# A change to a kernel

A Trainium2 kernel in Tile. Each change is traced through the code before it is run; then its result is given, and at the end why.

## The inputs

The reference program's inputs, by name, type and shape:

~~~text
x: float32 [8, 2048, 64]
adj: float32 [2048, 2048]
L0_gnn_H: float32 [2048, 64]
L0_gnn_W: float32 [64, 64]
L0_gnn_W_ind: float32 [64, 64]
L0_gnn_a_node: float32 [64]
L0_gnn_a_gn: float32 [64]
L0_gnn_a_ge: float32 [64]
L0_gnn_fcW: float32 [64, 128]
L0_gnn_fcb: float32 [128]
L0_gnn_av: float32 [128]
L1_gnn_W: float32 [64, 64]
L2_gnn_node_embeddings: float32 [2048, 16]
L2_gnn_weights_pool: float32 [16, 4, 64, 64]
L2_gnn_bias_pool: float32 [16, 64]
L3_gnn_intervention_value: float32 [1, 64]
L3_gnn_W1: float32 [64, 128]
L3_gnn_b1: float32 [64]
L3_gnn_W2: float32 [64, 64]
L3_gnn_b2: float32 [64]
~~~

## The kernel

This version passes the check below. Parts that the changes do not touch are left out, as marked.

~~~python
from contextlib import ExitStack
import concourse.bass as bass
import concourse.tile as tile
from concourse import mybir
from concourse.masks import make_identity, make_upper_triangular
from concourse._compat import with_exitstack
F32 = mybir.dt.float32
F32R = mybir.dt.float32r
BF16 = mybir.dt.bfloat16
I32 = mybir.dt.int32
U32 = mybir.dt.uint32
U8 = mybir.dt.uint8
# ... lines 13 to 15 left out
PSUM = bass.MemoryType.PSUM
# ... lines 17 to 49 left out
):
    nc = tc.nc
    B, N, F = out.shape
    E = h_nt.shape[2]
    D = emb.shape[1]
    P = 128
    NT = N // P
    NP = B // 2
    C = 512
    NCH = N // C
    JT = C // P
    BF = B * F
    assert 2 * F == P and 2 * E == P and B == 8 and N % C == 0 and BF == C
    const = ctx.enter_context(tc.tile_pool(name="const", bufs=1))
    dram = ctx.enter_context(tc.tile_pool(name="dram", bufs=1, space=DRAM))
    adj_pool = ctx.enter_context(tc.tile_pool(name="adj", bufs=1, side="right"))
# ... lines 66 to 113 left out
    def split(pool, src, tag, bufs, shape, eng=nc.vector, pin=False):
# ... lines 115 to 118 left out
        kept(eng.tensor_tensor(lo, src, hi.bitcast(F32) if eng is nc.gpsimd else hi, ALU.subtract))
        return hi, lo
    def mm(*args, **kw):
        tc.keep_in_program_order(nc.tensor.matmul(*args, **kw))
    def transpose(dst, src):
        tc.keep_in_program_order(nc.tensor.transpose(dst, src, ident))
    ident = const.tile([P, P], F32, name="ident")
    make_identity(nc, ident)
    ident_r = const.tile([P, P], F32R, name="ident_r")
    nc.vector.tensor_copy(ident_r, ident)
    ones = const.tile([P, P], F32, name="ones")
    nc.vector.memset(ones, 1.0)
    neg_half = const.tile([P, 32], F32, name="neg_half")
    nc.vector.memset(neg_half, -0.5)
    dinv = const.tile([P, NT], F32, name="dinv")
    fcav = const.tile([P, 2, 2, P], F32, name="fcav")
    flat = fcav.rearrange("p i b f -> p (i b f)")
    fc2, bd_ind, av2 = flat[:, 0:P], flat[:, P:2 * P], flat[:, 2 * P:2 * P + F]
    fcb_col, av_col = flat[:, 2 * P + F:2 * P + F + 1], flat[:, 2 * P + F + 1:2 * P + F + 2]
    age = flat[:, 2 * P + F + 2:2 * P + 2 * F + 2]
    MIX = 2 * P + 2 * F + 2
    wrong = const.tile([P, 7], F32, name="wrong")
    nc.vector.memset(wrong, 0.0)
    va_scope = ExitStack()
    va = va_scope.enter_context(tc.tile_pool(name="va", bufs=1))
    hy_scope = ExitStack()
    hy = hy_scope.enter_context(tc.tile_pool(name="hy", bufs=1))
    tab2 = hy.tile([P, C], F32R, name="tab2")
    ts2 = hy.tile([P, 16], F32R, name="ts2")
    order = hy.tile([P, NT], U32, name="order")
    def staged(name):
        return va.tile([P, JT, P], F32, tag="x", name=name, bufs=2)
    def load_adj(t, g):
        tc.keep_in_program_order(nc.gpsimd.dma_start(adj[t][g], adj_t[t * P:(t + 1) * P, cols(g, N // 2)]))
    def adj_c(t, c):
        return adj[t][c // 2][:, cols(c % 2)]
    def onto_diagonal(t, eng, op):
        block = adj_c(t, t // JT)[:, cols(t % JT, P)]
        eng.tensor_tensor(block, block.bitcast(F32), ident, op)
    ones_r = hy.tile([P, P], F32R, name="ones_r")
    nc.vector.tensor_copy(ones_r, ones)
    number = hy.tile([P, 12], F32, name="number")
    for i in range(12):
        nc.gpsimd.memset(number[:, i:i + 1], -1.0 - i)
    deg4 = hy.tile([P, C], F32, name="deg4")
    HROW = BF + 8 + E
    hs_hbm = dram.tile([N, HROW], F32, name="hs_hbm")
    x1_hbm = [dram.tile([P, NT, P], F32, name=f"x1_hbm{p}") for p in range(NP)]
    x2_hbm = [dram.tile([P, NT, P], F32, name=f"x2_hbm{p}") for p in range(NP - 1)]
    inv_hbm = dram.tile([P, N], F32, name="inv_hbm")
    gs_hbm = dram.tile([N, BF], F32, name="gs_hbm")
    u0_hbm = [dram.tile([P, N], F32, name=f"u0_hbm{p}") for p in range(NP)]
    terms = [dram.tile([NP * P, N], F32, name=f"{name}_hbm") for name in ("xt", "u1", "u2", "u3")]
    xt_hbm, u1_hbm, u2_hbm, u3_hbm = ([a[p * P:(p + 1) * P, :] for p in range(NP)] for a in terms)
    est_hbm = dram.tile([P, N], F32, name="est_hbm")
    adj_hbm = dram.tile([8, P, N], F32, name="adj_hbm")
    wst_hbm = dram.tile([P, F // 2, P], F32, name="wst_hbm")
    y_hbm = dram.tile([N // 256, F, B, 4, F], F32, name="y_hbm")
    xb_hbm = dram.tile([NP, P, NT, P], F32, name="xb_hbm")
    x3_hbm = dram.tile([NP, P, NT, P], F32, name="x3_hbm")
    bias_hbm = dram.tile([P, NT, F], F32, name="bias_hbm")
    XT, XB = 1, NP
    def adj_tile(pool, t):
        return [pool.tile([P, N // 2], F32R, name=f"adj{t}_{g}") for g in range(2)]
    LEND, LENT = 7, 8
    def column_halves(a):
        return [a[:, cols(g, N // 2)] for g in range(2)]
    def lent_tiles():
        tiles = []
        for i in range(2):
            more = adj_pool.tile([P, LENT // 2, N], F32R, tag=f"more{i}", name="adj_more")
            tiles += [column_halves(more[:, k, :]) for k in range(LENT // 2)]
        return tiles
    adj = [adj_tile(adj_pool, t) for t in range(LEND)] + lent_tiles()
    hrows = {}
    def fetch_rows(t):
        if t < NT and t not in hrows:
            hrows[t] = hy.tile([P, HROW], F32, tag="hrow", name="hrow", bufs=4)
            tc.keep_in_program_order(nc.gpsimd.indirect_dma_start(
                out=hrows[t], out_offset=None, in_=hs_hbm[:],
# ... lines 199 to 206 stand in the diff
            nc.scalar.copy(slot[i * E:(i + 1) * E, :], pt)
        one_hot[t] = []
        for s in range(sum(n > t for n in SLOT_TILES)):
            o = hrp.tile([P, P], F32R, tag="o", name="o", bufs=17)
            if t == 0:
                tc.keep_in_program_order(
                    nc.vector.tensor_scalar(o, slot, float(s + 1), None, op0=ALU.is_equal)
                )
            else:
                far = hy.tile([P, P], BF16, tag="far", name="far", bufs=2)
                nc.scalar.activation(far, slot, AF.Abs, bias=number[:, s:s + 1])
                nc.scalar.activation(o, far, AF.Relu, bias=1.0, scale=-1.0)
            one_hot[t].append(o)
    def load_x(dst, p, c, eng=nc.sync):
        load = eng.dma_start(dst, x_n[p, c])
        if eng is nc.gpsimd:
            tc.keep_in_program_order(load)
    pending = []
    def later(n, f):
        pending.append([n, f])
    soon = []
    def after(n, f, *more):
        soon.append([n, lambda: (f(), after(*more) if more else None)])
    def tick():
        for e in pending + soon:
            e[0] -= 1
        while pending and pending[0][0] <= 0:
            pending.pop(0)[1]()
        for e in [e for e in soon if e[0] <= 0]:
            soon.remove(e)
            e[1]()
    places = {}
    xc, part = {}, {}
    mixed, free = set(), set()
    def fetch(p, c, eng=nc.sync):
        xc[p, c] = staged("xc")
        load_x(xc[p, c], p, c, eng)
    def parts(p, c):
        part[c] = split(va, xc.pop((p, c)), f"v{c}", 1, [P, JT, P], nc.gpsimd, p == 0)
    def products():
        deg1 = hy.tile([P, NT], F32, name="deg1")
        def degrees(g):
            du = pph.tile([P, 2, C], F32, tag="ph", name=f"du{g}", bufs=2)
            for t in range(NT):
                for i in range(2):
                    mm(
                        du[:, i, :], lhsT=ones_r, rhs=adj_c(t, 2 * g + i), start=t == 0, stop=t == NT - 1
                    )
                    yield
            for i in range(2):
                c = 2 * g + i
                r = slice(c * P // NCH, (c + 1) * P // NCH)
                evacuate(deg4[r, :], du[r, i, :])
        def inverses():
            pdc = places["small"]([P, JT, P], "pdc")
            for j in range(JT):
                transpose(pdc[:, j, :], deg4[:, cols(j, P)])
            pdc = pdc.rearrange("p j (c r) -> p c j r", c=NCH)[:, :, :, 0]
            d1 = deg1.rearrange("p (c j) -> p c j", c=NCH)
            nc.vector.tensor_scalar(d1, pdc, 1.0, None, op0=ALU.add)
            nc.gpsimd.tensor_tensor(dinv, deg1, neg_half[:, :NT], ALU.pow)
            nc.vector.tensor_scalar(d1, pdc, 1.0, None, op0=ALU.max)
            nc.vector.reciprocal(deg1, deg1)
            for _ in range(20):
                yield
            for c in range(NCH):
                pt = places["small"]([P, C], "pinv")
                for j in range(JT):
                    k = c * JT + j
                    transpose(pt[:, cols(j, P)], deg1[:, k:k + 1].to_broadcast([P, P]))
# ... lines 277 to 283 stand in the diff
                own = (2 * g, 2 * g + 1)
                ug = pph.tile([P, 2, C], F32, tag="ph", name="ug", bufs=2)
                u = {c: ug[:, c % 2, :] for c in own}
                turning = inverses() if p == 0 and g == 1 else iter(())
                for t in range(NT):
                    for i in range(2):
                        for c in own:
                            mm(
                                u[c], lhsT=part[t // JT][i][:, t % JT, :], rhs=adj_c(t, c),
                                start=t == 0 and i == 0, stop=t == NT - 1 and i == 1,
                            )
                            tick()
                            if t > 1:
                                next(turning, None)
                            yield
                    if p == NP - 1 and g == 1 and t % JT == JT - 1:
                        first_parts(t // JT, free)
                    if p + 1 < NP and t % JT == JT - 1:
                        c = t // JT
                        if g == 1:
                            parts(p + 1, c)
                        if g == 1 and c < 2 or g == 0 and c >= 2:
                            fetch(p + 1, (c + 2) % NCH)
                if p == NP - 1:
                    for t in range(g * NT // 2, (g + 1) * NT // 2):
                        onto_diagonal(t, nc.gpsimd, ALU.add)
                for c in own:
                    ut = va.tile([P, C], F32, tag="ut", name="ut", bufs=2)
                    nc.scalar.copy(ut, u[c])
                    nc.sync.dma_start(u0_hbm[p][:, cols(c)], ut)
                if p == 0 and g == 0:
                    yield from degrees(0)
                    yield from degrees(1)
    def fill(n):
        for _ in range(n):
            if next(filler, None) == "wait":
                tick()
    def first_parts(c, where):
        where.add(c)
        if c in mixed and c in free:
            l1_parts(0, c)
    ph_scope = ExitStack()
    pph = ph_scope.enter_context(tc.tile_pool(name="ph", bufs=1, space=PSUM))
    with tc.tile_pool(name="pa_ps", bufs=1, space=PSUM) as pps:
        pa_scope = ExitStack()
        pa = pa_scope.enter_context(tc.tile_pool(name="pa", bufs=1))
        xs_scope = ExitStack()
        xs = xs_scope.enter_context(tc.tile_pool(name="xs", bufs=1, side="right"))
        seen_x = pa.tile([P, 1], F32, name="seen_x")
        firsts = pa.tile([P, 2 * P + 6], F32, name="firsts")
        w0t, a2 = firsts[0:F, 0:P], firsts[0:F, P:P + 2]
        bd66 = firsts[:, P + 2:].rearrange("p (b f) -> p b f", b=2)
        nc.scalar.dma_start(firsts, first)
        m_n = pa.tile([P, NT, E], F32, name="m_n")
        nc.sync.dma_start(m_n, h_nt)
        m_en = pa.tile([P, 2 * HROW], F32, tag="st", name="m_en", bufs=3)[:, 0:2 * C]
        nc.scalar.dma_start(m_en, h_e2)
        xt = {}
        def fetch_xt(t):
            if t < NT:
                if t % (2 * XB) < XB:
                    xt[t] = xs.tile([P, NP, P], F32, tag="xt", name="xt", bufs=XB)
                else:
                    xt[t] = va.tile([P, NP, P], F32, tag=("v2h", "v2l", "v3h", "v3l")[t % XB], name="xt", bufs=1)
                nc.sync.dma_start(xt[t], x_t[t])
        for t in range(2 * XB):
            fetch_xt(t)
        so_scope = ExitStack()
        so = so_scope.enter_context(tc.tile_pool(name="so", bufs=1))
        tri = so.tile([P, P], BF16, name="tri")
        make_upper_triangular(nc, tri, 1.0, diag=False)
        ones_b = so.tile([P, P], BF16, name="ones_b")
        nc.vector.memset(ones_b, 1.0)
        iota = so.tile([P, P], BF16, name="iota")
        nc.gpsimd.iota(iota, [[1, P]], base=0, channel_multiplier=0, allow_small_or_imprecise_dtypes=True)
        row = so.tile([P, 1], F32, name="row")
        nc.gpsimd.iota(row, [[1, 1]], base=0, channel_multiplier=1, allow_small_or_imprecise_dtypes=True)
        caps = so.tile([P, BINS], F32, name="caps")
        for s in range(BINS):
            nc.gpsimd.memset(caps[:, s:s + 1], float(P * SLOT_TILES[s]) if s < len(SLOT_TILES) else 0.0)
# ... lines 364 to 375 left out
        pw = pps.tile([P, 2], F32, tag="sm", name="pw", bufs=2)
# ... lines 377 to 394 left out
        pr = pps.tile(bins, F32, tag="sm", name="pr", bufs=2)
# ... lines 396 to 407 left out
        pc = pps.tile([P, BINS], F32, tag="sm", name="pc", bufs=2)
# ... lines 409 to 417 left out
        pcm = pcm.rearrange("p k (t e) -> p (k t) e", e=E)
        mt = so.tile([P, 2 * C], BF16, name="mt")
        nc.vector.tensor_scalar(mt, m_en, 0.0, None, op0=ALU.is_gt)
        for t in range(NT // 2):
            for k in range(2):
                r = slice(k * E, (k + 1) * E)
# ... lines 424 to 426 left out
        slot = pa.tile([P, NT, E], BF16, name="slot")
        nc.vector.tensor_tensor(slot, pcm, m_n, ALU.mult)
        def place():
# ... lines 430 to 450 left out
            po = pps.tile([P, 2, NT], F32, tag="sm", name="po", bufs=2)
# ... lines 452 to 464 left out
        seen = pa.tile([P, NT, B, 2], F32, name="seen")
        pagg = pps.tile([P, C], F32, tag="agg", name="pagg", bufs=1)
        G = B // 2
        for t in range(NT):
# ... lines 469 to 487 left out
            lr = pa.tile([P, B], F32, tag="lr", name="lr", bufs=2)
# ... lines 489 to 506 left out
            for k in range(2):
                nc.tensor.matmul(
                    pagg[k * E:(k + 1) * E, 0:G * (F + 1)], lhsT=m_n[:, t, :], rhs=ex[:, k].rearrange("p g c -> p (g c)"),
                    start=t == 0, stop=t == NT - 1,
                )
            if t in paced:
                behind(seen[:, t, 0, 0:1])
                load_adj(paced[t], 0)
            if t in (9, 11):
                parts(0, (t - 9) // 2)
        nc.vector.tensor_reduce(
            wrong[:, 2:3], seen.rearrange("p t b c -> p (t b c)"), AX.X, ALU.max, apply_absolute_value=True
        )
        xs_scope.close()
        adj_end = ctx.enter_context(tc.tile_pool(name="adj_end", bufs=1, side="right"))
        adj += [adj_tile(adj_end, t) for t in range(NT - XT, NT)]
        fetch_rows(0)
        fetch_rows(1)
        for c in (2, 3):
            fetch(0, c)
            parts(0, c)
        for t in range(len(paced) + 5, NT):
            load_adj(t, 0)
        to_load = [(t, 1) for t in range(NT)]
        pa_scope.close()
        hrp_scope = ExitStack()
        hrp = hrp_scope.enter_context(tc.tile_pool(name="hrp", bufs=1))
        ta_scope = ExitStack()
        ta = ta_scope.enter_context(tc.tile_pool(name="ta", bufs=1, side="right"))
        places["small"] = lambda shape, name: pps.tile(shape, F32, tag="sm", name=name, bufs=2)
        filler = products()
        fill(8)
        gv = pagg[:, 0:G * (F + 1)].rearrange("p (g c) -> p g c", c=F + 1)
        den = ta.tile([P, G], F32, name="den")
        nc.vector.tensor_scalar(den, gv[:, :, F], 1.0e-30, None, op0=ALU.max)
        nc.vector.reciprocal(den, den)
        agg = ta.tile([P, G, F], F32, name="agg")
        nc.vector.tensor_tensor(agg, gv[:, :, 0:F], den[:, :, None].to_broadcast([P, G, F]), ALU.mult)
        he = ta.tile([P, G, F], F32, name="he")
        nc.scalar.activation(he, agg, AF.Exp)
        nc.vector.tensor_scalar(he, he, -1.0, None, op0=ALU.add)
        nc.vector.scalar_tensor_tensor(he, agg, 0.0, he, op0=ALU.max, op1=ALU.min)
        pht = pps.tile([P, 2, P], F32, tag="sm", name="pht", bufs=2)
        for q in range(2):
            transpose(pht[:, q, :], he[:, 2 * q:2 * q + 2, :].rearrange("p b f -> p (b f)"))
        fill(4)
        het = ta.tile([P, 2, P], F32, name="het")
        nc.scalar.copy(het, pht)
        tf = ta.tile([P, 2, 2, P], F32, name="tf")
        for b in range(2):
            s = slice(b * F, (b + 1) * F)
            pf = pps.tile([P, 2, P], F32, tag="sm", name="pf", bufs=2)
            mm(pf, lhsT=fc2[s, :], rhs=het[s], start=True, stop=True)
            nc.scalar.activation(tf[:, b], pf, AF.Tanh, bias=fcb_col)
        fill(4)
        tab = ta.tile([P, G, F], F32, name="tab")
        tsm = ta.tile([P, 2, G], F32, name="tsm")
        sc = ta.tile([P, 2, G], F32, name="sc")
        nc.vector.tensor_tensor(tab, agg, age[:, None, :].to_broadcast([P, G, F]), ALU.mult)
        nc.vector.tensor_reduce(sc[:, 0, :], tab, AX.X, ALU.add)
        nc.vector.tensor_scalar(sc[:, 0, :], sc[:, 0, :], CLIP, -CLIP, op0=ALU.min, op1=ALU.max)
        nc.scalar.activation(tsm[:, 0, :], sc[:, 0, :], AF.Exp, scale=-1.0)
        nc.vector.scalar_tensor_tensor(
            tab, agg, 1.0, tsm[:, 0, :, None].to_broadcast([P, G, F]), op0=ALU.add, op1=ALU.mult
        )
        lower, upper = slice(0, E), slice(E, P)
        def stack(dst, src, name, pin):
            kept = tc.keep_in_program_order if pin else lambda i: i
            rounded = ta.tile(list(src.shape), F32R, name=name)
            kept(nc.scalar.copy(dst[lower, 0], src[lower]))
            kept(nc.scalar.copy(rounded[upper], src[upper]))
            kept(nc.scalar.copy(dst[lower, 1], src[upper]))
            kept(nc.vector.tensor_tensor(dst[upper, 0], src[lower], dst[lower, 0], ALU.subtract))
            kept(nc.vector.tensor_tensor(dst[upper, 1], src[upper], rounded[upper], ALU.subtract))
        stack(tab2.rearrange("p (k n) -> p k n", k=2), tab.rearrange("p g f -> p (g f)"), "tabr", False)
        pse = pps.tile([P, 2, 2], F32, tag="sm", name="pse", bufs=2)
        for q in range(2):
            for b in range(2):
                mm(pse[:, q, b:b + 1], lhsT=tf[:, b, q, :], rhs=av_col, start=True, stop=True)
        nc.vector.tensor_scalar(
            sc[:, 1, :], pse.rearrange("p q b -> p (q b)"), CLIP, -CLIP, op0=ALU.min, op1=ALU.max
        )
        nc.scalar.activation(tsm[:, 1, :], sc[:, 1, :], AF.Exp)
        nc.vector.tensor_reduce(
            wrong[:, 3:4], sc.rearrange("p i b -> p (i b)"), AX.X, ALU.max, apply_absolute_value=True
# ... lines 592 to 598 stand in the diff
    mp0 = mix_scope.enter_context(tc.tile_pool(name="mix0", bufs=1, side="right"))
    with ExitStack() as pb_scope:
        pps = pb_scope.enter_context(tc.tile_pool(name="pb_ps", bufs=1, space=PSUM))
        places["small"] = lambda shape, name: pps.tile(shape, F32, tag="mm", name=name, bufs=3)
        pl = pb_scope.enter_context(tc.tile_pool(name="pl", bufs=1))
        def begin(t):
            k = tiles.index(t)
            for ahead in tiles[k + 2:k + 4]:
                fetch_rows(ahead)
            hrow = hrows.pop(t)
# ... lines 609 to 615 stand in the diff
            nc.vector.tensor_tensor(
                R[:, 0:S], ps[:, 0:S, 0, :], hrow[:, None, BF:BF + 8].to_broadcast([P, S, B]), ALU.add
            )
            nc.vector.tensor_reduce(R[:, S], ps[:, 0:S, 1, :].rearrange("p s b -> p b s"), AX.X, ALU.add)
            nc.vector.reciprocal(R[:, 0:S + 1], R[:, 0:S + 1])
            co = pl.tile([P, 12, B], F32, tag="co", name="co", bufs=2)
# ... lines 622 to 633 stand in the diff
                for i, (l, r) in enumerate(((ident_r, both[0]), (ident_r, both[1]), (ohs[s], tab2))):
                    mm(pz, lhsT=l, rhs=r, start=i == 0, stop=i == 2)
                if s == 0 and k + 1 < NT:
                    fill(3)
                    now = begin(tiles[k + 1])
                fill(5)
                for _ in range(2):
# ... lines 641 to 657 stand in the diff
                in_=acc.rearrange("p b f -> p (b f)"), in_offset=None,
            )
    hrp_scope.close()
    hy_scope.close()
    lp_scope = ExitStack()
    lp = lp_scope.enter_context(tc.tile_pool(name="l1", bufs=1))
    mp = mix_scope.enter_context(tc.tile_pool(name="mix", bufs=1, side="right"))
    lps_scope = ExitStack()
    lps = lps_scope.enter_context(tc.tile_pool(name="l1_ps", bufs=1, space=PSUM))
    bd_w1 = on_diagonal(lp.tile([P, P], F32, name="bd_w1"), w1_t)
    w1_m = lp.tile([P, 1], F32, name="w1_m")
    centre(bd_w1, w1_m)
    bp = lp.tile([D, F], F32, name="bp")
    nc.sync.dma_start(bp, b_pool)
    nc.vector.tensor_reduce(w1_m[0:D], bp, AX.X, ALU.add)
    nc.vector.scalar_tensor_tensor(bp, w1_m[0:D].to_broadcast([D, F]), -1.0 / F, bp, op0=ALU.mult, op1=ALU.add)
    def wide(c):
        return slice(c * JT, (c + 1) * JT)
    uts, invs, gts, gns, inds, tts, rs = {}, {}, {}, {}, {}, {}, {}
    xn, done, stored, due = [], [0] * NP, set(), set()
    pin = tc.keep_in_program_order
    def normalized(pool, r, dst, centred, then):
        groups = 2 * JT
        r, dst = grouped(r), grouped(dst)
        wide_r = [P, groups, F]
        var, vare, rstd, mean = (
            pool.tile([P, groups], F32, tag=f"ln_{n}", name=f"ln_{n}", bufs=2) for n in "verm"
        )
        xc = pool.tile(wide_r, F32, tag="ln_c", name="ln_c", bufs=1)
        squares, src = (xc, r) if centred else (r, xc)
        def square():
            if not centred:
                pin(nc.vector.tensor_reduce(mean, r, AX.X, ALU.add))
                pin(nc.vector.scalar_tensor_tensor(
                    xc, mean[:, :, None].to_broadcast(wide_r), -1.0 / F, r, op0=ALU.mult, op1=ALU.add
                ))
            pin(nc.scalar.activation(squares, src, AF.Square))
        def power():
            pin(nc.vector.tensor_reduce(var, squares, AX.X, ALU.add))
            pin(nc.vector.tensor_scalar(vare, var, 1.0 / F, EPS, op0=ALU.mult, op1=ALU.add))
            pin(nc.gpsimd.tensor_tensor(rstd, vare, neg_half[:, :groups], ALU.pow))
        def scale():
            pin(nc.vector.tensor_tensor(dst, src, rstd[:, :, None].to_broadcast(wide_r), ALU.mult))
            then()
        return square, 5, power, 9, scale
    steps = NP * NCH
    def mix_load(i):
        if i < steps:
            p, c = divmod(i, NCH)
            uts[i] = mp0.tile([P, C], F32, tag="ut0", name="ut0", bufs=2)
            nc.sync.dma_start(uts[i], u0_hbm[p][:, cols(c)])
            invs[i] = mp0.tile([P, C], F32, tag="inv0", name="inv0", bufs=2)
            nc.sync.dma_start(invs[i], inv_hbm[:, cols(c)])
    def mix_ind(i):
        pi = lps.tile([P, C], F32, tag="mm", name="pi", bufs=4)
        mm(pi, lhsT=bd_ind, rhs=uts.pop(i), start=True, stop=True)
        inds[i] = mp.tile([P, C], F32, tag="ind", name="ind", bufs=3)
        inv = invs.pop(i)
        after(3, lambda: pin(nc.vector.tensor_tensor(inds[i], pi, inv, ALU.mult)))
    def mix_g(i):
        p, c = divmod(i, NCH)
        gn = mp.tile([P, JT, P], F32, tag="gn", name="gn", bufs=2)
        nc.sync.dma_start(
            gn, gs_hbm.rearrange("(p t) f -> p t f", t=NT)[:, wide(c), p * P:(p + 1) * P]
        )
        gns[i] = gn
        pg = lps.tile([P, C], F32, tag="mm", name="pg", bufs=4)
        for j in range(JT):
            transpose(pg[:, cols(j, P)], gn[:, j, :])
        gts[i] = mp.tile([P, C], F32, tag="gt", name="gt", bufs=2)
        pin(nc.scalar.activation(gts[i], pg, AF.Identity, bias=-1.0))
    def mix_x(i):
        if i < steps:
            rs[i] = mp.tile([P, JT, P], F32, tag="r", name="r", bufs=2)
            load_x(rs[i], *divmod(i, NCH))
    def mix_scores(i):
        t1 = []
        for src in (inds[i], gts[i]):
            for b in range(2):
                s = slice(b * F, (b + 1) * F)
                pf = lps.tile([P, C], F32, tag="mm", name="pf", bufs=4)
# ... lines 739 to 750 left out
        pd = lps.tile([P, C], F32, tag="mm", name="pd", bufs=4)
# ... lines 752 to 761 left out
        pt = lps.tile([P, C], F32, tag="mm", name="pt", bufs=4)
# ... lines 763 to 793 left out
        po = lps.tile([P, JT, P], F32, tag="mm", name="po", bufs=4)
# ... lines 795 to 871 left out
    xnp = ctx.enter_context(tc.tile_pool(name="xnp", bufs=1, side="right"))
# ... lines 873 to 876 left out
    ap_ = ap_scope.enter_context(tc.tile_pool(name="apt", bufs=1))
# ... lines 878 to 894 left out
        pb = lps.tile([P, JT, F], F32, tag="mm", name="pb", bufs=4)
# ... lines 896 to 914 left out
    for _ in filler:
# ... lines 916 to 920 left out
    def apt_tile(c, t):
        s = lps.tile([P, C], F32, tag="mm", name="s", bufs=4)
        mm(s, lhsT=el[:, cols(t, P)], rhs=er[c], start=True, stop=True)
        pt = va.tile([P, C], F32, tag=("v0h", "v0l", "v1h", "v1l")[t % 4], name="pt", bufs=1)
        nc.scalar.activation(pt, s, AF.Exp)
        nc.vector.tensor_scalar(pt, pt, 1.0, None, op0=ALU.max)
        if t == 0:
            accs[c] = lp.tile([P, C], F32, tag="r", name="acc", bufs=2) if c else va.tile([P, C], F32, tag="v2h", name="acc", bufs=1)
# ... lines 929 to 933 left out
        sums = lps.tile([P, C], F32, tag="mm", name="sums", bufs=4)
        mm(sums, lhsT=ones, rhs=accs.pop(c), start=True, stop=True)
# ... lines 936 to 943 left out
    for i, (c, t) in enumerate(order_ct):
        ahead += [apt_tile(*ct) for ct in order_ct[i + 2:i + 3]]
        pt = ahead.pop(0)
        if t == 0:
            ug = [pph.tile([P, 2, C], F32, tag="ph", name="ua", bufs=2) for _ in range(2)]
# ... lines 949 to 980 left out
        pn = lps.tile([P, JT, P], F32, tag="mm", name="pn", bufs=4)
# ... lines 982 to 985 left out
        pt = lps.tile([P, C], F32, tag="mm", name="pt", bufs=4)
# ... lines 987 to 1081 left out
    def centred_raw(k):
# ... lines 1083 to 1089 left out
        def both():
# ... lines 1091 to 1099 left out
        return (
            [lambda i=i: add_up(i) for i in range(4)] + [both] + [lambda r=r: subtract(r) for r in parts_w]
# ... lines 1102 to 1151 left out
    def load_unit(u):
        c, k = divmod(u, 2)
        t = xnp.tile([P, B, Q], F32, tag=f"xn{(3, 0, 1)[u % 3]}", name="xg")
# ... lines 1155 to 1165 left out
        return lps.tile([P, C], F32, tag="mm", name=name, bufs=4)
    def first_h(p, c, h, kept=lambda i: i):
        pt = bank("pt")
# ... lines 1169 to 1187 left out
    for _ in filler:
# ... lines 1189 to 1199 left out
    def form(g, s):
# ... lines 1201 to 1204 left out
        else:
            banks = [wps.tile([P, 2, Q], F32, tag="one", name="pw", bufs=2) for _ in range(2)]
# ... lines 1207 to 1222 left out
    py = {}
    def multiply(g, v):
# ... lines 1225 to 1227 left out
        both = py[v - v % 2]
        for i in range(4):
            for j in range(4):
                n = O4 * j + 4 * v + i
                mm(
                    both[32 * j:32 * (j + 1), v % 2, i], lhsT=xg[2 * c + k][:, n], rhs=w_four[k][:, n],
                    start=k == 0 and i == 0, stop=k == 1 and i == 3,
                )
        if v % 2 and k:
            dst = sums_2[:, c % 2, 4 * v - 4:4 * v + 4, hf * H:(hf + 1) * H]
            src = both.rearrange("p a i m o -> p (a i) m o")
            for m in range(4):
                picks.append(lambda m=m: pick(dst, src[:, :, m, :], m, m == 0))
    def chunk_end(c):
# ... lines 1242 to 1264 left out
        def power(h):
            var, rstd = (l2.tile([P, B], F32, tag=f"ln_{n}", name=f"ln_{n}", bufs=2) for n in "vr")
            pin(nc.vector.tensor_reduce(var, grouped(xs[h]), AX.X, ALU.add))
            pin(nc.vector.tensor_scalar(var, var, 1.0 / F, EPS, op0=ALU.mult, op1=ALU.add))
            pin(nc.gpsimd.tensor_tensor(rstd, var, neg_half[:, :B], ALU.pow))
            stds.append(rstd)
        def scale():
            for h in range(2):
                r, y = stds[h][:, :, None].to_broadcast([P, B, F]), grouped(ys[h])
# ... lines 1274 to 1326 left out
    def return_adj(tiles, eng):
        for t in tiles:
# ... lines 1329 to 1353 left out
        pm = lps.tile([P, 3, P], F32, tag="mm", name="pm", bufs=4)
# ... lines 1355 to 1358 left out
        pm1 = lps.tile([P, 1], F32, tag="mm", name="pm1", bufs=4)
        mm(pm1, lhsT=bd_v, rhs=b2c, start=True, stop=True)
# ... lines 1361 to 1366 left out
        po = lps.tile([P, JT, P], F32, tag="mm", name="po", bufs=4)
# ... lines 1368 to 1408 left out
                pl = lps.tile([1, 1], F32, tag="mm", name="pl", bufs=4)
# ... lines 1410 to 1417 left out
    def opening():
        uo = [pph.tile([P, 2, C], F32, tag="ph", name="u", bufs=2) for _ in range(2)]
# ... lines 1420 to 1423 left out
        def passes(tiles):
            for g in range(2):
                for t in tiles:
# ... lines 1427 to 1437 left out
        for n, _ in enumerate(work):
# ... lines 1439 to 1448 left out
        for n, _ in enumerate(passes([*range(LEND, 12)])):
# ... lines 1450 to 1455 left out
        for n, _ in enumerate(passes([*range(12, NT)])):
# ... lines 1457 to 1549 left out
):
    nc = tc.nc
    B, N, F = x.shape
    E = h_en.shape[0]
    D = emb.shape[1]
    P = 128
    NT = N // P
    NP = B // 2
    C = 512
    NCH = N // C
    JT = C // P
    assert 2 * F == P and 2 * E == P and fc_w.shape[1] == P and B % 2 == 0 and N % C == 0
# ... lines 1562 to 1566 left out
    for b in range(B):
# ... lines 1568 to 1606 left out
    def to_rows(psum, tag, bufs, tiles):
        t = psum.tile([P, C], F32, tag=tag, name=tag, bufs=bufs)
        for j, a in enumerate(tiles):
# ... lines 1610 to 1630 left out
    with ExitStack() as l0:
# ... lines 1632 to 1645 left out
        with ExitStack() as hy:
            keep = hy.enter_context(tc.tile_pool(name="keep", bufs=1))
            h_t, gn_b, c_t, half_ge, neg_ha, one_a = ([] for _ in range(6))
            with tc.tile_pool(name="pre", bufs=1) as pre, tc.tile_pool(
                name="pre_ps", bufs=2, space=PSUM
            ) as pps:
# ... lines 1652 to 1657 left out
                m_ne = pre.tile([P, NT, E], U8, name="m_ne")
                hraw = pre.tile([P, N], F32, tag="lg", name="hraw")
                for b in range(2):
                    nc.scalar.dma_start(hraw[b * E:(b + 1) * E, :], h_en)
                nc.vector.tensor_scalar(m_en, hraw, 0.0, None, op0=ALU.is_gt)
                hraw_n = pre.tile([P, NT, E], F32, tag="cn", name="hraw_n")
                nc.scalar.dma_start(hraw_n, h_ne.rearrange("(t p) e -> p t e", p=P))
                nc.vector.tensor_scalar(m_ne, hraw_n, 0.0, None, op0=ALU.is_gt)
                for p in range(NP):
# ... lines 1667 to 1676 left out
                    for c in range(NCH):
                        tiles = range(c * JT, (c + 1) * JT)
                        pt = to_rows(pps, "tr", 2, [xn[:, p, t, :] for t in tiles])
                        evacuate(x_t[:, cols(c)], pt)
                        ph = pps.tile([P, C], F32, tag="mm", name="ph", bufs=4)
                        nc.tensor.matmul(ph, lhsT=bd_w, rhs=x_t[:, cols(c)], start=True, stop=True)
                        evacuate(ht[:, cols(c)], ph)
                        pn = pps.tile([P, C], F32, tag="mm", name="pn", bufs=4)
                        for j, t in enumerate(tiles):
# ... lines 1686 to 1690 left out
                        pg = pps.tile([P, C], F32, tag="mm", name="pg", bufs=4)
                        nc.tensor.matmul(pg, lhsT=bd_gn, rhs=ht[:, cols(c)], start=True, stop=True)
                        evacuate(gb[:, cols(c)], pg)
                        psc = pps.tile([P, C], F32, tag="mm", name="psc", bufs=4)
# ... lines 1695 to 1706 left out
                    for c in range(NCH):
                        tiles = range(c * JT, (c + 1) * JT)
                        pt = to_rows(pps, "tr", 2, [lg[:, cols(t, P)] for t in tiles])
                        evacuate(al_n[:, c * JT:(c + 1) * JT, :], pt.rearrange("p (t f) -> p t f", f=P))
                    pa = pps.tile([P, P], F32, tag="sm", name="pa")
# ... lines 1712 to 1717 left out
                    pat = pps.tile([P, P], F32, tag="sm", name="pat")
                    nc.tensor.transpose(pat, ag, ident)
                    agg_t = pre.tile([P, E], F32, tag="aggt", name="agg_t")
# ... lines 1721 to 1723 left out
                    hg = keep.tile([P, E], F32, name=f"half_ge{p}")
                    na = keep.tile([P, E], F32, name=f"neg_ha{p}")
                    oa = keep.tile([P, E], F32, name=f"one_a{p}")
# ... lines 1727 to 1729 left out
                    pge = pps.tile([P, E], F32, tag="sm", name="pge")
# ... lines 1731 to 1734 left out
                    he = pre.tile([P, E], F32, tag="he", name="he")
# ... lines 1736 to 1739 left out
                    pf = pps.tile([P, 2, E], F32, tag="sm", name="pf")
                    for b in range(2):
                        nc.tensor.matmul(pf[:, b, :], lhsT=fcz[:, b, :], rhs=he, start=True, stop=True)
                    tf = pre.tile([P, 2, E], F32, tag="tf", name="tf")
                    nc.scalar.activation(tf, pf, AF.Tanh, bias=fcb_col)
                    pse = pps.tile([P, 2, E], F32, tag="sm", name="pse")
# ... lines 1746 to 1749 left out
                    se = pre.tile([P, 2, E], F32, tag="se", name="se")
                    nc.vector.tensor_copy(se, pse)
                    cn = pre.tile([P, NT, 2, E], F32, tag="cn", name=f"cn{p}")
                    nc.gpsimd.memset(cn, NEG)
                    for b in range(2):
                        nc.vector.copy_predicated(
                            cn[:, :, b, :], m_ne, se[:, b:b + 1, :].to_broadcast([P, NT, E])
# ... lines 1757 to 1760 left out
                    wide = [P, NT * 2, E]
# ... lines 1762 to 1767 left out
                    for c in range(NCH):
                        tiles = range(c * JT, (c + 1) * JT)
                        pt = to_rows(
                            pps, "tr", 2, [cn[:, t].rearrange("p b e -> p (b e)") for t in tiles]
                        )
                        evacuate(ct[:, cols(c)], pt)
            W = 2 * C
            with tc.tile_pool(name="edge", bufs=1) as ep, tc.tile_pool(
                name="edge_ps", bufs=2, space=PSUM
            ) as eps:
                pick = ep.tile([P, E, 2, F], F32, name="pick")
                for b in range(2):
                    nc.vector.tensor_copy(
                        pick[:, :, b, :],
                        ident[:, b * E:(b + 1) * E][:, :, None].to_broadcast([P, E, F]),
                    )
                for p in range(NP):
                    for hf in range(N // W):
                        acc = eps.tile([P, W], F32, tag="acc", name=f"acc{p}_{hf}")
                        for e in range(E):
                            cb = eps.tile([P, W], F32, tag="cb", name="cb")
                            for k in range(2):
                                nc.tensor.matmul(
                                    cb[:, cols(k)], lhsT=pick[:, e].rearrange("p b f -> p (b f)"),
# ... lines 1792 to 1808 left out
                            nc.vector.tensor_tensor(v, v, cb, ALU.mult)
                            for k in range(2):
                                nc.tensor.matmul(
                                    acc[:, cols(k)], lhsT=ident, rhs=v[:, cols(k)],
                                    start=e == 0, stop=e == E - 1,
                                )
                        g = ep.tile([P, W], F32, tag="d", name="g", bufs=2)
                        nc.vector.tensor_scalar(g, acc, -1.0, None, op0=ALU.add)
                        nc.sync.dma_start(g_hbm[p][:, cols(hf, W)], g)
        adj_pool = ctx.enter_context(tc.tile_pool(name="adj", bufs=1, side="right"))
# ... lines 1819 to 1824 left out
        def product(psum, lhs, plus_identity=False):
            u = [psum.tile([P, C], F32, tag=f"u{c}", name=f"u{c}", bufs=1) for c in range(NCH)]
# ... lines 1827 to 1840 left out
        with tc.tile_pool(name="deg_b", bufs=1) as dbp:
            inv_deg = dbp.tile([P, N], F32, name="inv_deg")
            with tc.tile_pool(name="deg", bufs=1) as dp, tc.tile_pool(
# ... lines 1844 to 1863 left out
            with tc.tile_pool(name="mix", bufs=1) as mp, tc.tile_pool(
# ... lines 1865 to 1873 left out
                        pi = mps.tile([P, C], F32, tag="mm", name="pi", bufs=4)
# ... lines 1875 to 1880 left out
                                pf = mps.tile([P, C], F32, tag="mm", name="pf", bufs=4)
# ... lines 1882 to 1885 left out
                        pd = mps.tile([P, C], F32, tag="mm", name="pd", bufs=4)
# ... lines 1887 to 1898 left out
    with tc.tile_pool(name="l1", bufs=1) as lp, tc.tile_pool(name="l1_ps", bufs=1, space=PSUM) as lps:
# ... lines 1900 to 1909 left out
                po = lps.tile([P, JT, P], F32, tag="mm", name="po", bufs=4)
# ... lines 1911 to 1920 left out
    with tc.tile_pool(name="l2c", bufs=1) as cp:
# ... lines 1922 to 1924 left out
        with tc.tile_pool(name="apt", bufs=1) as ap_:
# ... lines 1926 to 1930 left out
            with tc.tile_pool(name="max_ps", bufs=1, space=PSUM) as xps:
# ... lines 1932 to 1958 left out
            with tc.tile_pool(name="apt_ps", bufs=1, space=PSUM) as aps:
                for c in range(NCH):
                    u = [aps.tile([P, C], F32, tag=f"u{p}", name=f"u{p}") for p in range(NP)]
                    acc = ap_.tile([P, C], F32, tag="acc", name="acc", bufs=2)
                    for t in range(NT):
                        s = aps.tile([P, C], F32, tag="s", name="s", bufs=3)
                        nc.tensor.matmul(s, lhsT=et[:, cols(t, P)], rhs=et[:, cols(c)], start=True, stop=True)
                        pt = ap_.tile([P, C], F32, tag="pt", name="pt", bufs=4)
# ... lines 1967 to 1970 left out
                        if t == 0:
                            nc.gpsimd.tensor_copy(acc, pt)
                        else:
                            nc.gpsimd.tensor_tensor(acc, acc, pt, ALU.add)
# ... lines 1975 to 1979 left out
                    nc.tensor.matmul(psum_row, lhsT=ones, rhs=acc, start=True, stop=True)
# ... lines 1981 to 1986 left out
        with tc.tile_pool(name="l2", bufs=1) as lp, tc.tile_pool(name="l2_ps", bufs=1, space=PSUM) as lps:
# ... lines 1988 to 1994 left out
            for p in range(NP):
# ... lines 1996 to 2003 left out
                for c in range(NCH):
                    tiles = range(c * JT, (c + 1) * JT)
# ... lines 2006 to 2008 left out
                    pt = to_rows(lps, "tr", 1, [xn[:, p, t, :] for t in tiles])
                    for b in range(2):
                        evacuate(xg[b][0:F, 0, :], pt[halves[b], :])
                    pt = to_rows(lps, "tr", 1, [u1n[:, t, :] for t in tiles])
# ... lines 2013 to 2039 left out
    with tc.tile_pool(name="l3", bufs=1) as lp, tc.tile_pool(name="l3_ps", bufs=1, space=PSUM) as lps:
# ... lines 2041 to 2070 left out
                        ph = lps.tile([P, C], F32, tag="mm", name="ph", bufs=4)
# ... lines 2072 to 2075 left out
                        po = lps.tile([P, JT, P], F32, tag="mm", name="po", bufs=4)
# ... lines 2077 to 2111 left out
def kernel(**inputs):
# ... lines 2113 to 2118 left out
    B, N, F = a["x"].shape
    xt = a["x"].reshape(B // 2, 2, N // 128, 128, F).transpose(2, 1, 4, 0, 3).reshape(N // 128, 2 * F, B // 2, 128)
    xn = a["x"].reshape(B // 2, 2, N // 512, 4, 128, F).transpose(0, 2, 4, 3, 1, 5)
    xn = xn.reshape(B // 2, N // 512, 128, 4, 2 * F)
# ... lines 2123 to 2187 left out
~~~

## The check

Each version is built for the chip and then run in the instruction-level simulator with its race detector on. The run must end, and the outputs must be finite and agree with the reference within bounds. A version can fail by a data race, a semaphore race, a deadlock, NaN or inf, wrong values, a read of memory that it has not written, or a refusal by the build. The simulator fills memory that was never written with NaN and refuses most reads of bytes that still belong to an earlier tile. Tile gives a tile its slot at its first write; tiles of one tag take their slots in the order in which the code first writes them, while other ready work may be reordered; a deadlock over slots is found when the kernel is built. The race detector takes semaphore waits and drains, with what follows from them, as order. Queue order serves between TensorE's matmuls and transposes, except in the row-tile case below; on another engine it does not order a compute instruction's write after an earlier compute instruction's read, whatever the distance. It also counts as data races, when nothing orders them, two engines on one PSUM bank and 32-partition quadrant, reads included; two matmuls from different row tiles of one tiling mode into one bank and quadrant; and two Pool instructions in which different Q7 cores both read or both write the same 16 partitions, the cores being counted from each operand's start partition. A wait on an engine's compute instruction covers its earlier compute instructions. Most reads of SBUF or PSUM bytes last written under another tensor's name are refused, padding included.

## Change 1, to the kernel above

~~~diff
--- before.py
+++ after.py
@@ -199,8 +199,7 @@
                 in_offset=bass.IndirectOffsetOnAxis(ap=order[:, t:t + 1], axis=0),
             ))
     one_hot = {}
-    def slots(t, psum, tag, bufs):
-        pt = psum.tile([E, P], F32, tag=tag, name="pslot", bufs=bufs)
+    def slots(t, pt):
         transpose(pt, hrows[t][:, BF + 8:])
         slot = hy.tile([P, P], BF16, tag="slot", name="slot", bufs=2)
         for i in range(2):
@@ -277,7 +276,7 @@
                 row = va.tile([P, C], F32, tag="ut", name="inv", bufs=2)
                 nc.scalar.copy(row, pt)
                 nc.sync.dma_start(inv_hbm[:, cols(c)], row)
-                for _ in range(4):
+                for _ in range(11):
                     yield
         for p in range(NP):
             for g in range(2):
@@ -592,7 +591,7 @@
         )
         nc.vector.tensor_scalar(wrong[:, 2:4], wrong[:, 2:4], LIMIT, None, op0=ALU.is_gt)
         stack(ts2.rearrange("p (i k g) -> p k i g", i=2, k=2), tsm, "tsr", True)
-        slots(0, pps, "sm", 2)
+        slots(0, pps.tile([E, P], F32, tag="sm", name="pslot", bufs=2))
         fill(4)
         ta_scope.close()
     mix_scope = ExitStack()
@@ -609,7 +608,8 @@
             both = split(hrp, hrow[:, 0:BF], "hr", 2, [P, BF], nc.vector if t == 0 else nc.gpsimd, t == 0)
             ohs = one_hot.pop(t)
             S = len(ohs)
-            ps = pps.tile([P, 12, 2, B], F32, tag="ps", name="ps", bufs=1)
+            side = pps.tile([P, C], F32, tag="ps", name="ps", bufs=1)
+            ps = side[:, 0:12 * 2 * B].rearrange("p (s i b) -> p s i b", i=2, b=B)
             for s, o in enumerate(ohs):
                 mm(ps[:, s].rearrange("p i b -> p (i b)"), lhsT=o, rhs=ts2, start=True, stop=True)
             R = pl.tile([P, 13, B], F32, tag="R", name="R", bufs=2)
@@ -622,12 +622,12 @@
             nc.vector.tensor_tensor(
                 co[:, 0:S], ps[:, 0:S, 1, :], R[:, S:S + 1, :].to_broadcast([P, S, B]), ALU.mult
             )
-            return S, both, ohs, R, co
+            return S, both, ohs, R, co, side[0:E, C - P:]
         tiles = [*range(NT - 2), NT - 1, NT - 2]
         now = begin(0)
-        slots(tiles[1], pps, "mm", 3)
+        slots(tiles[1], now[-1])
         for k, t in enumerate(tiles):
-            S, both, ohs, R, co = now
+            S, both, ohs, R, co, _ = now
             acc = pl.tile([P, B, F], F32, tag="acc", name="acc", bufs=2)
             for s in range(S):
                 pz = pps.tile([P, C], F32, tag="mm", name="pz", bufs=3)
@@ -641,17 +641,17 @@
                     if to_load:
                         load_adj(*to_load.pop(0))
                 if s == max(0, S - 5) and k + 2 < NT:
-                    slots(tiles[k + 2], pps, "mm", 3)
+                    slots(tiles[k + 2], now[-1])
                 z = pz.rearrange("p (b f) -> p b f", f=F)
                 nc.vector.tensor_tensor(z, z, R[:, s, :, None].to_broadcast([P, B, F]), ALU.mult)
                 y = pl.tile([P, B, F], F32, tag="y", name="y", bufs=3)
                 nc.scalar.activation(y, z, AF.Exp, bias=-1.0)
-                nc.vector.scalar_tensor_tensor(y, z, 1.0, y, op0=ALU.max, op1=ALU.min)
+                nc.vector.scalar_tensor_tensor(z, z, 1.0, y, op0=ALU.max, op1=ALU.min)
                 cb = co[:, s, :, None].to_broadcast([P, B, F])
                 if s == 0:
-                    nc.vector.tensor_tensor(acc, y, cb, ALU.mult)
+                    nc.vector.tensor_tensor(acc, z, cb, ALU.mult)
                 else:
-                    nc.vector.tensor_tensor(y, y, cb, ALU.mult)
+                    nc.vector.tensor_tensor(y, z, cb, ALU.mult)
                     nc.gpsimd.tensor_tensor(acc, acc, y, ALU.add)
             nc.gpsimd.indirect_dma_start(
                 out=gs_hbm[:], out_offset=bass.IndirectOffsetOnAxis(ap=order[:, t:t + 1], axis=0),
~~~

### Trace

1. The diff, hunk by hunk.
 - `slots(t, pt)`: takes the destination as an argument instead of making a `pslot` tile.
 - `inverses`: the spacing after each `inv_hbm` store goes from 4 to 11 yields (tag `ut`, the "small" PSUM tiles, `inv_hbm`).
 - `slots(0, ...)`: makes its own `[E, P]` tile, tag `sm`, bufs 2.
 - `begin`: the `ps` tile becomes `side`, `[P, C]` F32, tag `ps`, bufs 1. `ps` is its columns 0:192 as (12, 2, 8).
 - `begin` returns also `side[0:E, C - P:]`, and `slots(tiles[1], now[-1])` uses it. The unpacking takes one item more.
 - In the trip, `slots(tiles[k + 2], now[-1])`. The max/min result goes to `z` in PSUM instead of `y`, and the multiplies read `z`.

2. Geometry. Adjacency tiles are 7 + 8 + 1, so NT = 16, N = 2048, NCH = 4 and JT = 4. `side` is 512 fp32, or 2 KiB: exactly one bank. Before, `ps` had 192 fp32 and PSUM pads to one bank, so the count stays: `ph` 2 × 2 banks, `mm` 3, `ps` 1, in all 8. The slot view is partitions 0:64, columns 384:512, disjoint from columns 0:192. Columns 192:384 are never written. The reads are `ps[:, 0:S, 0, :]`, `ps[:, 0:S, 1, :]` and `pt`; each of these is written first by `mm(ps[:, s]...)` for s < S, or by the transpose. Nothing unwritten is read.

3. Do the accumulate flags in the shared bank do harm? The Trainium skill (PSUM page) says that a first matmul clears the bits of the whole bank over the quadrants written, and not the data. Each `ps` matmul has `start=True, stop=True`, a group of one, and so is the transpose. No partial sum is open when a bit is cleared. The data in the other columns stay. Closed.

4. Can TensorE's transpose hit the bank while VectorE reads `ps`, or ScalarE's copies meet VectorE's reads? Disjoint columns do not help, since collisions go by bank and quadrant. In order: `begin` issues the S matmuls, then the VectorE reads, ending with `co[:, 0:S]` from `ps[:, 0:S, 1, :]`. Only then does `slots(..., now[-1])` issue `transpose(pt, ...)`. Both views belong to one tensor, `side`, and Tile serializes any pair of two engines on one bank within a tensor. So the transpose waits for the VectorE reads, and `nc.scalar.copy(slot[...], pt)` waits for the transpose. The read-against-read pair is ordered through it. The `ps` matmuls and the transpose use all 128 rows of the array, so no pair of row tiles arises.

5. Which `side` does each call get? Before the loop, `now = begin(0)` and `slots(tiles[1], now[-1])` use side 0. Trip k = 0: `S, both, ohs, R, co, _ = now` is unpacked from trip 0; at s = 0 `now = begin(tiles[1])` makes side 1. At s = max(0, S − 5) `slots(tiles[2], now[-1])` writes side 1. With S ≤ 5 both fall at s = 0, and `begin` stands first in the text. Middle trip k = 7: `begin(tiles[8])`, then `slots(tiles[9])` in that side. k = 13: `begin(tiles[14])`, `slots(tiles[15])`. k = 14: `begin(tiles[15])` and no `slots`. k = 15: neither. `one_hot.pop` for tiles[k+1] always follows its `slots` by one trip, as before. Row data: `begin` at index k fetches tiles[k+2:k+4], so the `hrows` entry is present.

6. With bufs 1, does side k+1 wait for something behind it? Its first write needs the VectorE reads and the two ScalarE copies of side k to end. The copies depend on the transpose of the previous trip. Moreover the matmuls of `begin(tiles[k+1])` need the one-hot tiles made from those very copies, so the wait adds no dependency on later work. At the start the transpose waits for the `co` chain of `begin(0)`, which needs no later matmul. No cycle.

7. Tag `mm`, bufs 3, loses the `pslot` tiles but holds `pz` longer: until the multiply that reads `z`. Trip s: matmuls, `z = z*R`, exp, max/min into `z`, multiply. The fourth `pz` waits for the first one's multiply. At s = 0 that multiply writes `acc` (bufs 2), so it waits for the scatter of trip k − 2, on the Pool queue. That scatter needs earlier adds and earlier Pool work, all before it in the text. A `y` slot (bufs 3) whose tile three back was made at s > 0 waits for the Pool add on it, as already. Every edge points back in program order, and TensorE work is pinned in that order.

8. Operands of `scalar_tensor_tensor(z, z, 1.0, y)`: one PSUM input, `y` in SBUF, a 4-byte output in PSUM; legal for VectorE. The multiplies take `z` from PSUM and `cb` from SBUF, again one PSUM input. Is `z` overwritten while ScalarE reads it? The exp writes `y`, and the max/min reads `y`, so its wait covers the exp's read. Is `y` overwritten while max/min still reads it? The next multiply reads `z`, which max/min wrote; that wait covers it. The arithmetic is the same: max(z, 1), then min with exp(z − 1), then times `cb`, in fp32.

9. Do 11 yields still fit? `next(turning, None)` runs for t = 2..15, 4 times each: 56 calls. Call 1 reaches the first of 20 yields, so row c = 0 is produced at call 21, and the others at 32, 43 and 54. 54 ≤ 56, so the last `inv_hbm` store is issued; only trailing yields are lost. With 4 they fell at 21, 25, 29, 33. Row tiles share `ut` with the u0 evacuation, which comes after call 56 in the text, so the tag order holds.

10. Does that later row still fall while `places["small"]` names an open pool? The filler has 64 yields for p = 0, g = 0, then 64 for the degrees, then 8 for t = 0, 1; call 54 is near yield 190. Fills give 20 before the loop, up to 45 from `fill(3)` and 5 per slot. About 25 slots in total suffice, over 16 trips with up to 12 slots each. The SLOT_TILES values are left out; the printed sizes (12 slots, 17 one-hot buffers) make this comfortable but do not prove it.

11. Weighing. The riskiest new access is the transpose into the bank of `ps`, beside VectorE's reads; the serialization of same-bank pairs within `side` closes it. The in-place `z` is closed by the chain through `y`. The 11-yield count fits with 2 calls to spare. What remains is the unseen slot total of step 10. The forecast is a pass.

Verdict before the run: it passes the check (chance of passing: 83 in 100).

### Result

The version passed the check.

## Why change 1 passed

A near version produced NaN or inf:

~~~text
NonfiniteError: inv_hbm_115 has 65536 nan elements, 100%
~~~

From that version to this one:

~~~diff
--- before.py
+++ after.py
@@ -277,5 +277,5 @@
                 nc.scalar.copy(row, pt)
                 nc.sync.dma_start(inv_hbm[:, cols(c)], row)
-                for _ in range(12):
+                for _ in range(11):
                     yield
         for p in range(NP):
~~~

The easiest place to break is the generator `turning = inverses()`. It is advanced only by `next(turning, None)` under `if t > 1:`, so t = 2 to 15, two i and two c each time: 14 × 4 = 56 calls. No printed line drains it afterwards, so any column not reached by call 56 is never stored.

The 20 opening yields use calls 1 to 20. With `for _ in range(11)`, the columns c = 0 to 3 are produced at calls 21, 32, 43 and 54, so the fourth `nc.sync.dma_start(inv_hbm[:, cols(c)], row)` is issued with two calls to spare. With 12 they fall at 21, 33, 45 and 57. Call 57 does not exist, so the last column block of `inv_hbm` stays unwritten.

The message fits: 65536 = 128 × 512, one `[P, C]` block, wholly NaN. It does not name the reader; likely it is the load `nc.sync.dma_start(invs[i], inv_hbm[:, cols(c)])` in `mix_load` at c = 3. The count comes from the code, the NaN fill from the check.

The other risk, the transpose into the bank of `ps`, is held by `side` being one tensor, whose same-bank accesses by two engines Tile serializes.

The trace in hindsight. Step 9 decided it: 56 calls, the fourth row at call 54, "only trailing yields are lost"; the near version, with 57 needed, confirms the count from the other side. Step 10 rested on the left-out `SLOT_TILES`; its recount holds (64 + 64 + 8 + 54 = 190, and 20 + 45 + 25 × 5 = 190), and the pass settles that the fills sufficed. The pass also agrees with steps 4 and 6 on the shared bank and the absence of a slot cycle, though it settles nothing about the chip.

To carry over. When spacing yields are added to a generator that is advanced by a bounded number of `next(..., None)` calls and never drained, count the call at which its last store is issued against the calls available.
